# A change to a kernel

A Trainium2 kernel in Tile. Each change is traced through the code before it is run; then its result is given, and at the end why.

## The inputs

From the reference program:

~~~python
kernel_name = 'mk_sandwich_d1_jaxref_r4_2899e7'
_drawn_inputs = setup_inputs
def setup_inputs(seed: int=0):
    np.random.seed(seed)
    _w = jnp.asarray
    def _L0_attn_setup():
        import jax, jax.numpy as jnp
        import numpy as np
        B, S, DIM, HD = (64, 200, 256, 128)
        BASE = 10000.0
        def _rope(t, cos, sin):
            tr = t[..., 0::2]
            ti = t[..., 1::2]
            rr = tr * cos - ti * sin
            ri = tr * sin + ti * cos
            return jnp.stack([rr, ri], axis=-1).reshape(t.shape)
        key = jax.random.key(seed)
        ks = jax.random.split(key, 5)
        x = jax.random.normal(ks[0], (B, S, DIM), jnp.float32)
        si = DIM ** (-0.5)
        so = HD ** (-0.5)
        wq = jax.random.normal(ks[1], (HD, DIM), jnp.float32) * si
        wk = jax.random.normal(ks[2], (HD, DIM), jnp.float32) * si
        wv = jax.random.normal(ks[3], (HD, DIM), jnp.float32) * si
        wo = jax.random.normal(ks[4], (DIM, HD), jnp.float32) * so
        return {'x': x, 'wq': wq, 'wk': wk, 'wv': wv, 'wo': wo}
    _L0_attn_in = _L0_attn_setup()
    def _L0_ffn_setup():
        import jax, jax.numpy as jnp
        import numpy as np
        EPS = 1e-09
        RMS_EPS = 1e-06
        TOP_K = 2
        LOOPS = 2
        def _rmsnorm(x, w):
            var = jnp.mean(x * x, axis=-1, keepdims=True)
            return x * jax.lax.rsqrt(var + RMS_EPS) * w
        def _swiglu(x, w1, w3, w2):
            h = jax.nn.silu(x @ w1) * (x @ w3)
            return h @ w2
        key = jax.random.key(seed)
        ks = jax.random.split(key, 5)
        B, S, D, F, E = (4, 512, 256, 512, 8)
        z = jax.random.normal(ks[0], (B, S, D), dtype=jnp.float32)
        norm_w = jnp.ones((D,), dtype=jnp.float32)
        router_w = jax.random.normal(ks[1], (D, E), dtype=jnp.float32) * 0.02
        w1 = jax.random.normal(ks[2], (E, D, F), dtype=jnp.float32) * 0.02
        w3 = jax.random.normal(ks[3], (E, D, F), dtype=jnp.float32) * 0.02
        w2 = jax.random.normal(ks[4], (E, F, D), dtype=jnp.float32) * 0.02
        return {'z': z, 'norm_w': norm_w, 'router_w': router_w, 'w1': w1, 'w3': w3, 'w2': w2}
    _L0_ffn_in = _L0_ffn_setup()
    _d = {'L0_attn_x': _L0_attn_in['x'], 'L0_attn_wq': _L0_attn_in['wq'], 'L0_attn_wk': _L0_attn_in['wk'], 'L0_attn_wv': _L0_attn_in['wv'], 'L0_attn_wo': _L0_attn_in['wo'], 'L0_ffn_norm_w': _L0_ffn_in['norm_w'], 'L0_ffn_router_w': _L0_ffn_in['router_w'], 'L0_ffn_w1': _L0_ffn_in['w1'], 'L0_ffn_w3': _L0_ffn_in['w3'], 'L0_ffn_w2': _L0_ffn_in['w2']}
    _x0 = _d['L0_attn_x']
    _d['L0_attn_x'] = jax.random.normal(jax.random.fold_in(jax.random.key(seed), 1), (2, 2048, 256), dtype=_x0.dtype)
    del _x0
    return _d
def setup_inputs(seed=0):
    import zlib
    import numpy as np
    out = dict(_drawn_inputs(seed))
    spreads = {'L0_ffn_norm_w': (1.0, 0.6)}
    factors = {'L0_ffn_router_w': 4.253, 'L0_ffn_w1': 3.705, 'L0_ffn_w3': 3.655, 'L0_ffn_w2': 3.656}
    for name, (base, spread) in spreads.items():
        noise = np.random.default_rng([zlib.crc32(name.encode()), seed]).standard_normal(out[name].shape)
        drawn = base * np.exp(spread * noise) if base else spread * noise
        out[name] = jnp.asarray(drawn.astype(out[name].dtype))
    for name, factor in factors.items():
        out[name] = (out[name] * factor).astype(out[name].dtype)
    return out
~~~

## The kernel

This version passes the check below. Parts that the changes do not touch are left out, as marked.

~~~python
import math
from contextlib import ExitStack
import concourse.bass as bass
import concourse.tile as tile
from concourse import mybir
from concourse._compat import with_exitstack
from concourse.masks import make_identity
F32 = mybir.dt.float32
I32 = mybir.dt.int32
AF = mybir.ActivationFunctionType
ALU = mybir.AluOpType
AX = mybir.AxisListType
PSUM = bass.MemoryType.PSUM
DRAM = bass.MemoryType.DRAM
P = 128
G = 4
LN_EPS = 1e-5
RMS_EPS = 1e-6
TOPK_EPS = 1e-9
LOOPS = 2
TOP_K = 2
@with_exitstack
# ... lines 23 to 38 left out
):
    nc = tc.nc
    B, S, D = x.shape
    HD = wq.shape[0]
    E, _, F = w1.shape
    ND = D // P
    NF = F // P
    TB = G * P
    NT = S // P
    NBS = S // TB
    NB = B * NBS
    SCALE = 1.0 / math.sqrt(HD)
    NX = TOP_K * NT + E - 1
    WE = 2 * ND * F + NF * D
    R = D + E + 4
    C_W, C_ID = D, D + E
    xb = x.rearrange("b s d -> (b s) d").rearrange("(n t p) d -> n p t d", t=G, p=P)
    x2 = x.rearrange("b s d -> (b s) d").rearrange("(n t p) d -> n p t d", t=2, p=P)
    ob = out.rearrange("b s d -> (b s) d").rearrange("(n t p) d -> n p t d", t=2, p=P)
    left = dict(side="left")
    right = dict(side="right")
    const = ctx.enter_context(tc.tile_pool(name="const", bufs=1, **left))
    wpool = ctx.enter_context(tc.tile_pool(name="experts", bufs=1, **left))
    small = ctx.enter_context(tc.tile_pool(name="small", bufs=4, **left))
    dram = ctx.enter_context(tc.tile_pool(name="scratch", bufs=1, space=DRAM))
    att_ctx = ctx.enter_context(ExitStack())
    big = att_ctx.enter_context(tc.tile_pool(name="big", bufs=2, **right))
    x1d = [
        [dram.tile([P, 2, D], F32, name=f"x1d{b}_{i}", tag=f"x1d{b}_{i}") for i in range(NT // 2)]
        for b in range(B)
    ]
    zd = [dram.tile([S + P, D], F32, name=f"zd{b}", tag=f"zd{b}") for b in range(B)]
    def zrows(b, i):
        return zd[b][2 * i * P : 2 * (i + 1) * P, :].rearrange("(t p) d -> p t d", p=P)
    xs_d = [
        [dram.tile([NX * P, R], F32, name=f"xs{b}_{l}", tag=f"xs{b}_{l}") for l in range(LOOPS)]
        for b in range(B)
    ]
    ident = const.tile([P, P], F32, name="ident")
    make_identity(nc, ident)
    neg_half = const.tile([P, NT], F32, name="neg_half")
    nc.vector.memset(neg_half, -0.5)
    order = const.tile([P, E, NT], F32, name="order")
    for e in range(E):
        nc.vector.memset(order[:, e, :], float(E - e))
    ones = const.tile([P, P], F32, name="ones")
    nc.vector.memset(ones, 1.0)
    before = const.tile([P, P], F32, name="before")
    nc.gpsimd.affine_select(
        out=before,
        in_=ones,
        pattern=[[1, P]],
# ... lines 91 to 95 left out
    steps = const.tile([P, E, NT], F32, name="steps")
    for t in range(NT):
        nc.vector.memset(steps[:, :, t], float(t * P))
    tiles_i = const.tile([P, NX, E], F32, name="tiles_i")
    for i in range(NX):
        nc.vector.memset(tiles_i[:, i, :], float(i))
    token = const.tile([P, NT, 1], I32, name="token")
    nc.gpsimd.iota(token[:, :, 0], pattern=[[P, NT]], base=0, channel_multiplier=1)
    nw = const.tile([P, D], F32, name="nw")
    csum = const.tile([P, E], F32, name="csum")
    woT = const.tile([P, D + E], F32, name="woT")
    mvs = [const.tile([P, 3, NT, 2], F32, name=f"mvs{b}") for b in range(B)]
    rds = [const.tile([P, 3, NT], F32, name=f"rds{b}") for b in range(B)]
    yw = [const.tile([P, NT, E], F32, name=f"yw{b}") for b in range(B)]
    wr = const.tile([P, ND, E], F32, name="wr")
    p_v = ctx.enter_context(tc.tile_pool(name="values", bufs=2, **left))
    wall = wpool.tile([P, E, WE], F32, name="wall")
    def rsqrt(dst, src, eps):
        n = dst.shape[1]
        v = small.tile([P, G], F32, tag="rs_v", name="rs_v")
        nc.vector.tensor_scalar_add(v[:, :n], src, eps)
        nc.gpsimd.tensor_tensor(dst, v[:, :n], neg_half[:, :n], ALU.pow)
    def ln_stats(src, n, kept=None):
        st = small.tile([P, G, 6], F32, tag="ln_st", name="ln_st")
        if kept is None:
            mv = small.tile([P, G, 2], F32, tag="ln_mv", name="ln_mv")
            rstd = small.tile([P, G], F32, tag="ln_rstd", name="ln_rstd")
        else:
            b, k, t0 = kept
            mv = mvs[b][:, k, t0 : t0 + n, :]
            rstd = rds[b][:, k, t0 : t0 + n]
        for t in range(n):
            nc.vector.bn_stats(st[:, t, :], src[:, t, :])
            nc.vector.bn_aggr(mv[:, t, :], st[:, t, :])
        rsqrt(rstd[:, :n], mv[:, :n, 1], LN_EPS)
        return mv, rstd
    def ln_apply(dst, src, mv, rstd, t):
        nc.vector.tensor_scalar(
            dst, src, mv[:, t, 0:1], rstd[:, t : t + 1], ALU.subtract, ALU.mult
        )
    def load_expert(e):
        a = ND * F
        nc.sync.dma_start(
            out=wall[:, e, :a].rearrange("p (c f) -> p c f", c=ND),
            in_=w1[e].rearrange("(p c) f -> p c f", p=P),
        )
        nc.sync.dma_start(
            out=wall[:, e, a : 2 * a].rearrange("p (c f) -> p c f", c=ND),
            in_=w3[e].rearrange("(p c) f -> p c f", p=P),
        )
        nc.sync.dma_start(
            out=wall[:, e, 2 * a :].rearrange("p (c d) -> p c d", c=NF),
            in_=w2[e].rearrange("(p c) d -> p c d", p=P),
        )
    def load_blocks(dst, rows, i, n):
        w = D // 4
        for b in range(4):
            nc.sync.dma_start(
                out=dst[32 * b : 32 * (b + 1), :].rearrange("t (a d) -> t a d", d=w),
                in_=rows[i * P : (i + n) * P, b * w : (b + 1) * w].rearrange(
                    "(a t) d -> t a d", t=32
                ),
            )
    def turn_blocks(dst, src):
        n = dst.shape[1]
        nc.vector.transpose(
            out=dst.rearrange("p c (a t) -> p a c t", t=32),
            in_=src.rearrange("p (a d c) -> p a c d", a=4, c=n),
        )
    cleared = {}
    def after(i, j):
        info = mybir.DependencyInfo(mybir.DependencyClass.Sync, mybir.DependencyReason.DATA)
        tc.add_manual_dep(i.ins, j.ins.name, info, reason="rows by index")
    class Turn:
        def __init__(self, b, loop):
            self.b, self.loop = b, loop
            self.scattered = []
        def start(self, pool, tag, bufs):
            self.zn = pool.tile([P, NT, R], F32, tag=tag, name="zn", bufs=bufs)
            self.lg = rpool.tile([P, E, NT], F32, tag="lg", name="lg", bufs=2)
            self.rms = rpool.tile([P, NT], F32, tag="rms", name="rms", bufs=2)
            nc.vector.tensor_copy(
                self.zn[:, :, C_ID:].bitcast(I32), token.to_broadcast([P, NT, R - C_ID])
            )
        def load(self, i):
            z = rpool.tile([P, 2, D], F32, tag="z", name="z", bufs=3)
            nc.sync.dma_start(out=z, in_=zrows(self.b, i))
            return z
        def load_blocks(self, i):
            zb = fp.tile([P, 2, ND, P], F32, tag="zb", name="zb", bufs=2)
            load_blocks(zb.rearrange("p a c t -> p (a c t)"), zd[self.b], 2 * i, 2)
            return zb
        def first_logits(self):
            full = [P, NT, E]
            def col(a):
                return a.rearrange("p (t o) -> p t o", o=1).to_broadcast(full)
            mx, my, m1 = (mvs[self.b][:, k, :, 0] for k in range(3))
            rx, ry, r1 = (rds[self.b][:, k, :] for k in range(3))
            sd = rpool.tile([P, NT], F32, tag="fl_sd", name="fl_sd")
            sh = rpool.tile([P, NT], F32, tag="fl_sh", name="fl_sh")
            acc = rpool.tile(full, F32, tag="cum", name="fl_acc")
            tmp = rpool.tile(full, F32, tag="pos", name="fl_tmp")
            ms = rpool.tile([P, NT], F32, tag="fl_ms", name="fl_ms")
            nc.vector.tensor_mul(ms, mvs[self.b][:, 2, :, 1], r1)
            nc.vector.tensor_mul(ms, ms, r1)
            nc.vector.tensor_scalar_add(ms, ms, RMS_EPS)
            nc.gpsimd.tensor_tensor(self.rms, ms, neg_half, ALU.pow)
            nc.vector.scalar_tensor_tensor(
                sd, mvs[self.b][:, 0, :, 1], LN_EPS, rx, ALU.add, ALU.mult
            )
            yield
            nc.vector.tensor_mul(sh, my, ry)
            nc.vector.tensor_tensor(sh, mx, sh, ALU.subtract)
            nc.vector.tensor_tensor(sh, sh, m1, ALU.subtract)
            nc.vector.tensor_tensor(acc, vn[self.b][:, :, HD:], col(sd), ALU.mult)
            nc.vector.tensor_tensor(tmp, yw[self.b], col(ry), ALU.mult)
            yield
            nc.vector.tensor_add(acc, acc, tmp)
            nc.vector.tensor_tensor(
                tmp, csum.rearrange("p (o e) -> p o e", o=1).to_broadcast(full), col(sh), ALU.mult
            )
            nc.vector.tensor_add(acc, acc, tmp)
            nc.vector.tensor_mul(sd, r1, self.rms)
            nc.vector.tensor_tensor(self.lg.rearrange("p e t -> p t e"), acc, col(sd), ALU.mult)
            yield
        def logits(self, pool, tag):
            z, zb = self.load(0), self.load_blocks(0)
            yield
            raw = rpool.tile([P, NT, E], F32, tag="pos", name="raw")
            waiting = None
            for i in range(NT // 2):
                now = z, zb
                if i + 1 < NT // 2:
                    z, zb = self.load(i + 1), self.load_blocks(i + 1)
                sq = fp.tile([P, D], F32, tag="sq", name="sq", bufs=1)
                for t in range(2):
# ... lines 232 to 237 left out
                zT = fp.tile([P, 2, ND, P], F32, tag="zT", name="zT", bufs=2)
                for t in range(2):
                    turn_blocks(zT[:, t], now[1].rearrange("p a c t -> p a (c t)")[:, t])
                if waiting is not None:
                    nc.vector.tensor_copy(raw[:, 2 * i - 2 : 2 * i, :], waiting)
                yield
                pl = pool.tile([P, 2, E], F32, tag=tag, name="pl")
# ... lines 245 to 256 left out
            ms = rpool.tile([P, NT], F32, tag="fl_ms", name="ms")
# ... lines 258 to 266 left out
        def first_of_largest(self, s, tag):
            full = [P, E, NT]
            m = rpool.tile([P, 1, NT], F32, tag=f"{tag}_m", name=f"{tag}_m")
            oh = rpool.tile([P, E, NT], F32, tag=f"{tag}_oh", name=f"{tag}_oh")
            km = rpool.tile([P, 1, NT], F32, tag="km", name="km")
            nc.vector.tensor_reduce(m[:, 0, :], s.rearrange("p e t -> p t e"), AX.X, ALU.max)
            nc.vector.tensor_tensor(oh, s, m.to_broadcast(full), ALU.is_equal)
            nc.vector.tensor_mul(oh, oh, order)
            nc.vector.tensor_reduce(km[:, 0, :], oh.rearrange("p e t -> p t e"), AX.X, ALU.max)
            nc.vector.tensor_tensor(oh, oh, km.to_broadcast(full), ALU.is_equal)
            return m, oh
        def route(self, pool, tag):
            full = [P, E, NT]
            by_t = "p e t -> p t e"
            s = rpool.tile(full, F32, tag="sco", name="sco")
            m = rpool.tile([P, 1, NT], F32, tag="lgm", name="lgm")
# ... lines 283 to 290 left out
            m1, oh1 = self.first_of_largest(s, "t1")
            yield
            s2 = rpool.tile(full, F32, tag="sco2", name="sco2")
            nc.vector.scalar_tensor_tensor(s2, oh1, -2.0, s, ALU.mult, ALU.add)
            m2, oh2 = self.first_of_largest(s2, "t2")
            ch = rpool.tile(full, F32, tag="ch", name="ch")
            nc.vector.tensor_add(ch, oh1, oh2)
            yield
            chf = ch.rearrange("p e t -> p (e t)")
            pc = pool.tile([P, 2, E * NT], F32, tag=tag, name="pc")
            nc.tensor.matmul(pc[:, 0, :], lhsT=before, rhs=chf, start=True, stop=True)
            nc.tensor.matmul(pc[:, 1, :], lhsT=ones, rhs=chf, start=True, stop=True)
            den = rpool.tile([P, 1, NT], F32, tag="den", name="den")
            nc.vector.tensor_add(den, m1, m2)
            nc.vector.tensor_scalar_add(den, den, TOPK_EPS)
            nc.vector.reciprocal(den, den)
            cw = self.zn[:, :, C_W : C_W + E]
            nc.vector.tensor_tensor(s, s, ch, ALU.mult)
            nc.vector.tensor_tensor(
                cw, s.rearrange(by_t), den.rearrange("p o t -> p t o").to_broadcast([P, NT, E]), ALU.mult
            )
            yield
            yield
            cum = rpool.tile(full, F32, tag="cum", name="cum")
            nc.vector.tensor_tensor_scan(
                cum.rearrange("p e t -> p (e t)"), ones[:, : E * NT], pc[:, 1, :], 0.0, ALU.mult, ALU.add
            )
            pos = rpool.tile(full, F32, tag="pos", name="pos")
# ... lines 319 to 321 left out
            )
            nc.vector.tensor_tensor(posf, posf, pc[:, 0, :], ALU.add)
            yield
            first = rpool.tile([P, E], F32, tag="first", name="first")
            num = rpool.tile([P, E, 1], F32, tag="num", name="num")
            nc.vector.memset(first[:, 0:1], 0.0)
            nc.vector.tensor_copy(first[:, 1:], cum[:, : E - 1, NT - 1])
            nc.vector.tensor_tensor(num[:, :, 0], cum[:, :, NT - 1], first, ALU.subtract)
            more = rpool.tile(full, F32, tag="sco2", name="more")
            nc.vector.tensor_tensor(more, num.to_broadcast(full), steps, ALU.is_gt)
            nt = rpool.tile([P, E], F32, tag="nt", name="nt")
            nc.vector.tensor_reduce(nt, more, AX.X, ALU.add)
            yield
            end = rpool.tile([P, 1, E], F32, tag="end", name="end")
            nc.vector.tensor_tensor_scan(
                end[:, 0, :], ones[:, :E], nt, 0.0, ALU.mult, ALU.add
            )
            off = rpool.tile([P, E, 1], F32, tag="off", name="off")
# ... lines 340 to 346 left out
            for k, oh in enumerate((oh1, oh2)):
                nc.vector.tensor_mul(oh, oh, pos)
                pf = rpool.tile([P, NT], F32, tag="pf", name="pf")
                nc.vector.tensor_reduce(pf, oh.rearrange(by_t), AX.X, ALU.add)
                pi = rpool.tile([P, NT], I32, tag=f"row{k}", name=f"row{k}", bufs=2)
# ... lines 352 to 354 left out
            past = rpool.tile([P, NX, E + 1], F32, tag="past", name="past")
# ... lines 356 to 359 left out
            self.of = rpool.tile([P, NX, E], F32, tag="of", name="of", bufs=2)
            nc.vector.tensor_tensor(self.of, past[:, :, :E], past[:, :, 1:], ALU.subtract)
            yield
            ef = rpool.tile([P, NX], F32, tag="ef", name="ef")
            nc.vector.tensor_reduce(ef, past[:, :, 1:E], AX.X, ALU.add)
            self.expert = rpool.tile([P, NX], I32, tag="expert", name="expert", bufs=2)
            nc.vector.tensor_copy(self.expert, ef)
            yield
        def sort(self):
            ahead = [self.load(0), self.load(1)]
            yield
            for i in range(NT // 2):
                z = ahead.pop(0)
                if i + 2 < NT // 2:
                    ahead.append(self.load(i + 2))
                for t in (2 * i, 2 * i + 1):
                    nc.vector.scalar_tensor_tensor(
                        self.zn[:, t, :D],
                        z[:, t % 2, :],
                        self.rms[:, t : t + 1],
                        nw,
                        ALU.mult,
                        ALU.mult,
                    )
                    self.scatter(t)
                    yield
        def scatter(self, t):
            group = f"rows{self.b}_{self.loop}"
            for k in range(2):
                i = nc.gpsimd.indirect_dma_start(
                    out=xs_d[self.b][self.loop],
                    out_offset=bass.IndirectOffsetOnAxis(ap=self.rows[k][:, t : t + 1], axis=0),
                    in_=self.zn[:, t, :],
                    in_offset=None,
                )
                nc.gpsimd.memset(small.tile([1, 1], F32, tag="gap", name="gap"), 0.0)
                tc.declare_no_dep(i.ins, group=group, reason="rows of different pairs")
                tc.add_to_no_dep_group(group, i.ins)
                after(i, cleared[self.b, self.loop])
                self.scattered.append(i)
        def before(self, pool, tag, zn_pool, zn_tag):
            self.start(zn_pool, zn_tag, 2 if zn_tag == "big" else 1)
            if self.loop == 0:
                yield from self.first_logits()
            else:
                yield from self.logits(pool, tag)
            yield from self.route(pool, tag)
            yield from self.sort()
        def finish(self):
            ahead = []
            for i in range(NT // 2 + 2):
                if i < NT // 2:
                    z = self.load(i)
                    x1 = fp.tile([P, 2, D], F32, tag="x1", name="x1", bufs=2)
                    nc.sync.dma_start(out=x1, in_=x1d[self.b][i])
                    ahead.append((z, x1))
                if i >= 2:
                    z, x1 = ahead.pop(0)
                    mv, rstd = ln_stats(z, 2)
                    yield
                    for t in range(2):
                        ln_apply(z[:, t, :], z[:, t, :], mv, rstd, t)
                    nc.gpsimd.tensor_tensor(z, z, x1, ALU.add)
                    nc.sync.dma_start(out=ob[self.b * NT // 2 + i - 2], in_=z)
                yield
    turns = [[Turn(b, loop) for loop in range(LOOPS)] for b in range(B)]
    qkT = []
    vn = []
    with tc.tile_pool(name="proj1", bufs=1, **right) as p1, tc.tile_pool(
        name="proj", bufs=2, **right
    ) as pp, tc.tile_pool(name="proj_t", bufs=3, space=PSUM) as ps_t, tc.tile_pool(
        name="proj_m", bufs=4, space=PSUM
    ) as ps_m:
        wqkvT = p1.tile([P, ND, 3 * HD + E], F32, name="wqkvT")
        wn = []
        for i, w in enumerate((wq, wk, wv)):
            t = p1.tile([P, D], F32, tag=f"wn{i}", name=f"wn{i}")
            nc.scalar.dma_start(out=t, in_=w)
            wn.append(t)
        won = p1.tile([P, ND, HD], F32, name="won")
        nc.scalar.dma_start(out=won, in_=wo.rearrange("(c p) h -> p c h", p=P))
        xs = []
        def load_x(n):
            t = pp.tile([P, G, D], F32, tag="x", name="x", bufs=2)
            nc.sync.dma_start(out=t, in_=xb[n])
            xs.append(t)
        load_x(0)
        cs = p1.tile([P, NT, HD // 2], F32, name="cs")
        sn = p1.tile([P, NT, HD // 2], F32, name="sn")
# ... lines 449 to 451 left out
        nc.scalar.dma_start(
            out=nw, in_=norm_w.rearrange("(o d) -> o d", o=1).to_broadcast([P, D])
        )
        rwn = p1.tile([P, ND, E], F32, name="rwn")
        nc.scalar.dma_start(out=rwn, in_=router_w.rearrange("(c p) e -> p c e", p=P))
        nc.scalar.dma_start(out=wr, in_=router_w.rearrange("(p c) e -> p c e", c=ND))
        nwp = p1.tile([P, ND, 1], F32, name="nwp")
        nwc = p1.tile([P, ND, 1], F32, name="nwc")
        with nc.allow_non_contiguous_dma("norm_w by partitions"):
            nc.scalar.dma_start(out=nwc, in_=norm_w.rearrange("(c p o) -> p c o", p=P, o=1))
            nc.scalar.dma_start(out=nwp, in_=norm_w.rearrange("(p c o) -> p c o", c=ND, o=1))
        nc.vector.tensor_tensor(wr, wr, nwp.to_broadcast([P, ND, E]), ALU.mult)
        for c in range(ND):
            tp = ps_t.tile([P, 3, P], F32, tag="tp", name="tp_w")
            for i in range(3):
                nc.tensor.transpose(tp[:, i, :], wn[i][:, c * P : (c + 1) * P], ident)
            nc.vector.tensor_copy(wqkvT[:, c, : 3 * HD].rearrange("p (i h) -> p i h", i=3), tp)
            nc.vector.tensor_scalar_mul(wqkvT[:, c, 3 * HD :], rwn[:, c, :], nwc[:, c, :])
        tp = ps_t.tile([P, ND, P], F32, tag="tp", name="tp_wo")
        for c in range(ND):
            nc.tensor.transpose(tp[:, c, :], won[:, c, :], ident)
        nc.vector.tensor_copy(woT[:, :D].rearrange("p (c d) -> p c d", c=ND), tp)
        tp = ps_t.tile([P, 2, E], F32, tag="tp", name="tp_wr")
        for c in range(ND):
            nc.tensor.matmul(
                tp[:, 0, :],
                lhsT=won[:, c, :],
                rhs=wqkvT[:, c, 3 * HD :],
                start=(c == 0),
                stop=(c == ND - 1),
# ... lines 482 to 492 left out
        def project(n):
            b, g = divmod(n, NBS)
            if g == 0:
                qkT.append(big.tile([P, 2, S], F32, tag="big", name="qkT"))
                vn.append(p_v.tile([P, NT, HD + E], F32, tag="v", name="v"))
# ... lines 498 to 501 left out
            h = pp.tile([P, G, D], F32, tag="h", name="h", bufs=1)
            for t in range(G):
                ln_apply(h[:, t, :], xt[:, t, :], mv, rstd, t)
            hT = pp.tile([P, ND, TB], F32, tag="hT", name="hT")
            for c in range(ND):
                tp = ps_t.tile([P, G, P], F32, tag="tp", name="tp_h")
# ... lines 508 to 510 left out
            qk = pp.tile([P, G, 2, HD], F32, tag="qk", name="qk")
            for t in range(G):
                ti = g * G + t
                pm = ps_m.tile([P, 3 * HD + E], F32, tag="pm", name="pm")
# ... lines 515 to 523 left out
                tc_ = pp.tile([P, 2, HD // 2, 2], F32, tag="rc", name="rc")
                ts_ = pp.tile([P, 2, HD // 2, 2], F32, tag="rs", name="rs")
# ... lines 526 to 541 left out
        def transpose_qk(n, qk):
            b, g = divmod(n, NBS)
            for j in range(2):
                tp = ps_t.tile([P, G, P], F32, tag="tp", name="tp_qk")
                for t in range(G):
                    nc.tensor.transpose(tp[:, t, :], qk[:, t, j, :], ident)
                nc.any.tensor_copy(
                    qkT[b][:, j, g * TB : (g + 1) * TB].rearrange("p (t s) -> p t s", t=G), tp
                )
        waiting = None
        for n in range(NB):
            qk = project(n)
            if waiting is not None:
                transpose_qk(*waiting)
            waiting = (n, qk)
        transpose_qk(*waiting)
        zero = p1.tile([P, 1, R], F32, name="zero")
        nc.vector.memset(zero, 0.0)
        nc.gpsimd.iota(
            zero[:, :, C_ID].bitcast(I32), pattern=[[0, 1]], base=S, channel_multiplier=1
        )
        for b in range(B):
            nc.sync.dma_start(out=zd[b][S:, :], in_=zero[:, 0, :D])
            for l in range(LOOPS):
                cleared[b, l] = nc.sync.dma_start(
                    out=xs_d[b][l].rearrange("(i p) r -> p i r", p=P),
                    in_=zero.to_broadcast([P, NX, R]),
                )
        for e in range(E):
            load_expert(e)
    rpool = ctx.enter_context(tc.tile_pool(name="route", bufs=1, **left))
    KC = 512
    NKC = S // KC
    QG = 2
    with tc.tile_pool(name="prob", bufs=2 * QG * NKC - 4, **right) as pprob, tc.tile_pool(
        name="probT", bufs=3, **right
    ) as ppt, tc.tile_pool(name="att", bufs=1, **right) as pa, tc.tile_pool(
        name="att_s", bufs=NKC, space=PSUM
    ) as ps_s, tc.tile_pool(name="att_t", bufs=2, space=PSUM) as ps_t, tc.tile_pool(
        name="att_o", bufs=1, space=PSUM
    ) as ps_o:
        def scores(b, qi):
            m4 = small.tile([P, NKC], F32, tag="m4", name="m4")
            chunks = []
            for c in range(NKC):
                sc = ps_s.tile([P, KC], F32, tag="sc", name="sc")
                nc.tensor.matmul(
                    sc,
                    lhsT=qkT[b][:, 0, qi * P : (qi + 1) * P],
                    rhs=qkT[b][:, 1, c * KC : (c + 1) * KC],
                    start=True,
                    stop=True,
                )
                nc.vector.tensor_reduce(m4[:, c : c + 1], sc, AX.X, ALU.max)
                chunks.append(sc)
            nm = small.tile([P, 1], F32, tag="nm", name="nm")
            nc.vector.tensor_reduce(nm, m4, AX.X, ALU.max)
            nc.vector.tensor_scalar_mul(nm, nm, -SCALE)
            pr = []
            s4 = small.tile([P, NKC], F32, tag="s4", name="s4")
            for c in range(NKC):
                pc = pprob.tile([P, KC], F32, tag="pr", name="pr")
                nc.scalar.activation(
                    pc, chunks[c], AF.Exp, bias=nm, scale=SCALE, accum_out=s4[:, c : c + 1]
                )
                pr.append(pc)
            rs = small.tile([P, 1], F32, tag="rsum", name="rsum", bufs=8)
            nc.vector.tensor_reduce(rs, s4, AX.X, ALU.add)
            nc.vector.reciprocal(rs, rs)
            return pr, rs
        def values(b, prs, po, k0, k1):
            for kk in range(k0, k1, 2):
                tp = ps_t.tile([P, 2, QG, P], F32, tag="tp", name="tp_p")
# ... lines 615 to 618 left out
                pt = ppt.tile([P, 2, QG * P], F32, tag="pt", name="pt")
# ... lines 620 to 632 left out
        def attention_out(b, q0, prs, po):
            i2 = q0 // QG
            xr = pa.tile([P, QG, D], F32, tag="xr", name="xr")
            nc.sync.dma_start(out=xr, in_=x2[b * NT // 2 + i2])
            oT = pa.tile([P, QG * P], F32, tag="oT", name="oT")
            nc.scalar.copy(oT, po)
            y = pa.tile([P, QG, D + E], F32, tag="y", name="y")
            for i, (_, rs) in enumerate(prs):
                py = ps_o.tile([P, D + E], F32, tag="py" if i == 0 else "po", name="py")
# ... lines 642 to 656 left out
        tiles = [(b, q) for b in range(B) for q in range(NT)]
        ready = [scores(*tiles[i]) for i in range(QG)]
        first = turns[0][0].before(ps_o, "py", big, "big")
        for i in range(0, len(tiles), QG):
            b, q0 = tiles[i]
            prs, ready = ready, []
            po = ps_o.tile([P, QG * P], F32, tag="po", name="po")
            for j in range(QG):
                if i + QG + j < len(tiles):
                    ready.append(scores(*tiles[i + QG + j]))
                values(b, prs, po, j * NT // QG, (j + 1) * NT // QG)
                if b == 1:
                    for _ in range(3):
                        next(first, None)
            attention_out(b, q0, prs, po)
        assert next(first, None) is None
    att_ctx.close()
    fp = ctx.enter_context(tc.tile_pool(name="ffn", bufs=2, **right))
    ps_h = ctx.enter_context(tc.tile_pool(name="ffn_h", bufs=2, space=PSUM))
    ps_y = ctx.enter_context(tc.tile_pool(name="ffn_y", bufs=2, space=PSUM))
    ps_r = ctx.enter_context(tc.tile_pool(name="ffn_r", bufs=2, space=PSUM))
    A = ND * F
    AHEAD = 6
    LAG = 5
    class Job:
        def __init__(self, turn, i):
            self.turn, self.i = turn, i
        def load(self, other):
            n = 1 if other is None else 2
            rows = xs_d[self.turn.b][self.turn.loop]
            xb = fp.tile([P, 2, D], F32, tag="xb", name="xb", bufs=4)
            xw = fp.tile([P, 2, R - D], F32, tag="xw", name="xw", bufs=8)
            load_blocks(xb[:, :n, :].rearrange("p a d -> p (a d)"), rows, self.i, n)
            nc.sync.dma_start(
                out=xw[:, :n, :],
                in_=rows[self.i * P : (self.i + n) * P, D:].rearrange("(a p) d -> p a d", p=P),
            )
            for k, job in enumerate((self, other)[:n]):
                job.xb, job.xw = xb[:, k, :], xw[:, k, :]
        def turned(self):
            self.xT = fp.tile([P, ND, P], F32, tag="xT", name="xT", bufs=4)
            turn_blocks(self.xT, self.xb)
        def weights(self):
            self.w = small.tile([P, 1], F32, tag="w", name="w", bufs=4)
            pick = small.tile([P, E], F32, tag="pick", name="pick")
            nc.vector.tensor_tensor_reduce(
                out=pick,
                in0=self.xw[:, :E],
                in1=self.turn.of[:, self.i, :],
                op0=ALU.mult,
                op1=ALU.add,
                scale=1.0,
                scalar=0.0,
                accum_out=self.w,
            )
        def hidden(self):
            self.e = nc.tensor.value_load(
                self.turn.expert[0:1, self.i : self.i + 1], min_val=0, max_val=E - 1
            )
            p1 = ps_h.tile([P, F], F32, tag="p1", name="p1")
            p3 = ps_h.tile([P, F], F32, tag="p3", name="p3")
            for j, ps in enumerate((p1, p3)):
                for c in range(ND):
                    o = j * A + c * F
                    nc.tensor.matmul(
                        ps,
                        lhsT=self.xT[:, c, :],
                        rhs=wall[:, bass.ds(self.e, 1), o : o + F].rearrange("p o f -> p (o f)"),
                        start=(c == 0),
                        stop=(c == ND - 1),
                    )
            self.a = fp.tile([P, F], F32, tag="a", name="a")
            nc.scalar.activation(self.a, p1, AF.Silu)
            self.p3 = p3
        def gate(self):
            g = fp.tile([P, F], F32, tag="g", name="g", bufs=3)
            nc.vector.tensor_tensor(g, self.a, self.p3, ALU.mult)
            self.gd = dram.tile([P, F], F32, tag="gd", name="gd", bufs=4)
            nc.sync.dma_start(out=self.gd, in_=g)
        def hidden_back(self):
            self.gb = fp.tile([P, F], F32, tag="gb", name="gb", bufs=3)
            w = F // 4
            for b in range(4):
                nc.sync.dma_start(
                    out=self.gb[32 * b : 32 * (b + 1), :].rearrange("t (a d) -> t a d", d=w),
                    in_=self.gd[:, b * w : (b + 1) * w].rearrange("(a t) d -> t a d", t=32),
                )
        def turn_hidden(self):
            self.gT = fp.tile([P, NF, P], F32, tag="gT", name="gT", bufs=3)
            turn_blocks(self.gT, self.gb)
        def mix(self):
            py = ps_y.tile([P, D], F32, tag="y", name="py")
            for f in range(NF):
                o = 2 * A + f * D
                nc.tensor.matmul(
                    py,
                    lhsT=self.gT[:, f, :],
                    rhs=wall[:, bass.ds(self.e, 1), o : o + D].rearrange("p o d -> p (o d)"),
                    start=(f == 0),
                    stop=(f == NF - 1),
                )
            y = fp.tile([P, D], F32, tag="y", name="y", bufs=3)
            nc.scalar.mul(y, py, self.w)
            nc.gpsimd.indirect_dma_start(
                out=zd[self.turn.b],
                out_offset=bass.IndirectOffsetOnAxis(
                    ap=self.xw[:, E : E + 1].bitcast(I32), axis=0
                ),
                in_=y,
                in_offset=None,
                compute_op=ALU.add,
            )
    seq = [turns[b][loop] for loop in range(LOOPS) for b in range(B)]
    jobs = [Job(turn, i) for turn in seq for i in range(NX)]
    n = len(jobs)
    def load(m):
        if m < n and jobs[m].i % 2 == 0:
            jobs[m].load(jobs[m + 1] if jobs[m].i + 1 < NX else None)
    beside = iter(())
    with tc.manual_schedule():
        for m in range(AHEAD):
            load(m)
        for m in range(2):
            jobs[m].turned()
        for m in range(n + LAG):
            k, i = divmod(m, NX)
            if k < len(seq):
                if i == (0 if k == 0 else LAG + 2):
                    if k + 1 < len(seq):
                        beside = seq[k + 1].before(ps_r, "r", fp, "zn")
                    else:
                        beside = seq[k - 1].finish()
            if 0 <= m - 1 < n:
                jobs[m - 1].gate()
            if 0 <= m - LAG:
                jobs[m - LAG].weights()
                jobs[m - LAG].mix()
            next(beside, None)
            if 0 <= m - 2 < n:
                jobs[m - 2].hidden_back()
            if 0 <= m - 3 < n:
                jobs[m - 3].turn_hidden()
            load(m + AHEAD)
            if m + 2 < n:
                jobs[m + 2].turned()
            if m < n:
                jobs[m].hidden()
            next(beside, None)
            if i == NX - 1 and k < len(seq):
                for _ in beside:
                    pass
        for _ in seq[-1].finish():
            pass
def _rope_tables(seq, hd):
    import numpy as np
    inv_freq = np.float32(1.0) / np.float32(10000.0) ** (
        np.arange(0, hd, 2, dtype=np.float32) / np.float32(hd)
    )
    ang = np.zeros((seq, hd // 2), np.float32)
    ang[1:] = np.arange(seq - 1, dtype=np.float32)[:, None] * inv_freq[None, :]
    def by_tile(a):
        return np.ascontiguousarray(a.reshape(seq // P, P, hd // 2).transpose(1, 0, 2))
    return by_tile(np.cos(ang)), by_tile(np.sin(ang))
_INS = [
    "L0_attn_x",
# ... lines 822 to 831 left out
def kernel(**inputs):
# ... lines 833 to 837 left out
    _, seq, _ = inputs["L0_attn_x"].shape
    arrays["rope_cos"], arrays["rope_sin"] = _rope_tables(seq, inputs["L0_attn_wq"].shape[0])
    args = [
        nc.dram_tensor(name, a.shape, mybir.dt.from_np(a.dtype), kind="ExternalInput").ap()
        for name, a in arrays.items()
    ]
    args.append(
        nc.dram_tensor("out_0", inputs["L0_attn_x"].shape, F32, kind="ExternalOutput").ap()
# ... lines 846 to 851 left out
~~~

## The check

Each version is built for the chip and then run in the instruction-level simulator with its race detector on. The run must end, and the outputs must be finite and agree with the reference within bounds. A version can fail by a data race, a semaphore race, a deadlock, NaN or inf, wrong values, a read of memory that it has not written, or a refusal by the build. The simulator fills memory that was never written with NaN and refuses most reads of bytes that still belong to an earlier tile. Tile gives a tile its slot at its first write; tiles of one tag take their slots in the order in which the code first writes them, while other ready work may be reordered; a deadlock over slots is found when the kernel is built. The race detector takes semaphore waits and drains, with what follows from them, as order. Queue order serves between TensorE's matmuls and transposes, except in the row-tile case below; on another engine it does not order a compute instruction's write after an earlier compute instruction's read, whatever the distance. It also counts as data races, when nothing orders them, two engines on one PSUM bank and 32-partition quadrant, reads included; two matmuls from different row tiles of one tiling mode into one bank and quadrant; and two Pool instructions in which different Q7 cores both read or both write the same 16 partitions, the cores being counted from each operand's start partition. A wait on an engine's compute instruction covers its earlier compute instructions. Most reads of SBUF or PSUM bytes last written under another tensor's name are refused, padding included.

## Change 1, to the kernel above

~~~diff
--- before.py
+++ after.py
@@ -108,7 +108,8 @@
     rds = [const.tile([P, 3, NT], F32, name=f"rds{b}") for b in range(B)]
     yw = [const.tile([P, NT, E], F32, name=f"yw{b}") for b in range(B)]
     wr = const.tile([P, ND, E], F32, name="wr")
-    p_v = ctx.enter_context(tc.tile_pool(name="values", bufs=2, **left))
+    p_v = att_ctx.enter_context(tc.tile_pool(name="values", bufs=2, **right))
+    xw = [const.tile([P, NT, E], F32, name=f"xw{b}") for b in range(B)]
     wall = wpool.tile([P, E, WE], F32, name="wall")
     def rsqrt(dst, src, eps):
         n = dst.shape[1]
@@ -129,24 +130,28 @@
             nc.vector.bn_aggr(mv[:, t, :], st[:, t, :])
         rsqrt(rstd[:, :n], mv[:, :n, 1], LN_EPS)
         return mv, rstd
+    def ln_bias(mv, rstd, n):
+        nb = small.tile([P, G], F32, tag="ln_nb", name="ln_nb")
+        nc.vector.scalar_tensor_tensor(
+            nb[:, :n], mv[:, :n, 0], -1.0, rstd[:, :n], ALU.mult, ALU.mult
+        )
+        return nb
     def ln_apply(dst, src, mv, rstd, t):
         nc.vector.tensor_scalar(
             dst, src, mv[:, t, 0:1], rstd[:, t : t + 1], ALU.subtract, ALU.mult
         )
+    def spread(dst, src, n):
+        w = 32 * n
+        for b in range(4):
+            nc.sync.dma_start(
+                out=dst[32 * b : 32 * (b + 1)],
+                in_=src[w * b : w * (b + 1)].rearrange("(c q) f -> q c f", q=32),
+            )
     def load_expert(e):
         a = ND * F
-        nc.sync.dma_start(
-            out=wall[:, e, :a].rearrange("p (c f) -> p c f", c=ND),
-            in_=w1[e].rearrange("(p c) f -> p c f", p=P),
-        )
-        nc.sync.dma_start(
-            out=wall[:, e, a : 2 * a].rearrange("p (c f) -> p c f", c=ND),
-            in_=w3[e].rearrange("(p c) f -> p c f", p=P),
-        )
-        nc.sync.dma_start(
-            out=wall[:, e, 2 * a :].rearrange("p (c d) -> p c d", c=NF),
-            in_=w2[e].rearrange("(p c) d -> p c d", p=P),
-        )
+        spread(wall[:, e, :a].rearrange("p (c f) -> p c f", c=ND), w1[e], ND)
+        spread(wall[:, e, a : 2 * a].rearrange("p (c f) -> p c f", c=ND), w3[e], ND)
+        spread(wall[:, e, 2 * a :].rearrange("p (c d) -> p c d", c=NF), w2[e], NF)
     def load_blocks(dst, rows, i, n):
         w = D // 4
         for b in range(4):
@@ -160,7 +165,7 @@
         n = dst.shape[1]
         nc.vector.transpose(
             out=dst.rearrange("p c (a t) -> p a c t", t=32),
-            in_=src.rearrange("p (a d c) -> p a c d", a=4, c=n),
+            in_=src.rearrange("p (a c d) -> p a c d", a=4, c=n),
         )
     cleared = {}
     def after(i, j):
@@ -207,7 +212,7 @@
             nc.vector.tensor_mul(sh, my, ry)
             nc.vector.tensor_tensor(sh, mx, sh, ALU.subtract)
             nc.vector.tensor_tensor(sh, sh, m1, ALU.subtract)
-            nc.vector.tensor_tensor(acc, vn[self.b][:, :, HD:], col(sd), ALU.mult)
+            nc.vector.tensor_tensor(acc, xw[self.b], col(sd), ALU.mult)
             nc.vector.tensor_tensor(tmp, yw[self.b], col(ry), ALU.mult)
             yield
             nc.vector.tensor_add(acc, acc, tmp)
@@ -310,7 +315,6 @@
                 cw, s.rearrange(by_t), den.rearrange("p o t -> p t o").to_broadcast([P, NT, E]), ALU.mult
             )
             yield
-            yield
             cum = rpool.tile(full, F32, tag="cum", name="cum")
             nc.vector.tensor_tensor_scan(
                 cum.rearrange("p e t -> p (e t)"), ones[:, : E * NT], pc[:, 1, :], 0.0, ALU.mult, ALU.add
@@ -406,21 +410,34 @@
             yield from self.route(pool, tag)
             yield from self.sort()
         def finish(self):
-            ahead = []
-            for i in range(NT // 2 + 2):
+            work = {}
+            for i in range(NT // 2 + 5):
+                j = i - 4
+                if j >= 0 and j in work:
+                    z, x1, mv, rstd = work.pop(j)
+                    nc.vector.tensor_tensor(z, z, x1, ALU.add)
+                    nc.sync.dma_start(out=ob[self.b * NT // 2 + j], in_=z)
+                j = i - 3
+                if j in work:
+                    z, x1, mv, rstd = work[j]
+                    nb = ln_bias(mv, rstd, 2)
+                    for t in range(2):
+                        nc.scalar.activation(
+                            z[:, t, :],
+                            z[:, t, :],
+                            AF.Identity,
+                            bias=nb[:, t : t + 1],
+                            scale=rstd[:, t : t + 1],
+                        )
+                j = i - 2
+                if j in work:
+                    work[j] = (*work[j], *ln_stats(work[j][0], 2))
                 if i < NT // 2:
-                    z = self.load(i)
-                    x1 = fp.tile([P, 2, D], F32, tag="x1", name="x1", bufs=2)
+                    z = fp.tile([P, 2, D], F32, tag="zf", name="zf", bufs=4)
+                    nc.sync.dma_start(out=z, in_=zrows(self.b, i))
+                    x1 = fp.tile([P, 2, D], F32, tag="x1", name="x1", bufs=4)
                     nc.sync.dma_start(out=x1, in_=x1d[self.b][i])
-                    ahead.append((z, x1))
-                if i >= 2:
-                    z, x1 = ahead.pop(0)
-                    mv, rstd = ln_stats(z, 2)
-                    yield
-                    for t in range(2):
-                        ln_apply(z[:, t, :], z[:, t, :], mv, rstd, t)
-                    nc.gpsimd.tensor_tensor(z, z, x1, ALU.add)
-                    nc.sync.dma_start(out=ob[self.b * NT // 2 + i - 2], in_=z)
+                    work[i] = z, x1
                 yield
     turns = [[Turn(b, loop) for loop in range(LOOPS)] for b in range(B)]
     qkT = []
@@ -454,12 +471,12 @@
         )
         rwn = p1.tile([P, ND, E], F32, name="rwn")
         nc.scalar.dma_start(out=rwn, in_=router_w.rearrange("(c p) e -> p c e", p=P))
-        nc.scalar.dma_start(out=wr, in_=router_w.rearrange("(p c) e -> p c e", c=ND))
+        spread(wr, router_w, ND)
         nwp = p1.tile([P, ND, 1], F32, name="nwp")
         nwc = p1.tile([P, ND, 1], F32, name="nwc")
         with nc.allow_non_contiguous_dma("norm_w by partitions"):
             nc.scalar.dma_start(out=nwc, in_=norm_w.rearrange("(c p o) -> p c o", p=P, o=1))
-            nc.scalar.dma_start(out=nwp, in_=norm_w.rearrange("(p c o) -> p c o", c=ND, o=1))
+            spread(nwp, norm_w.rearrange("(d o) -> d o", o=1), ND)
         nc.vector.tensor_tensor(wr, wr, nwp.to_broadcast([P, ND, E]), ALU.mult)
         for c in range(ND):
             tp = ps_t.tile([P, 3, P], F32, tag="tp", name="tp_w")
@@ -573,13 +590,15 @@
     KC = 512
     NKC = S // KC
     QG = 2
-    with tc.tile_pool(name="prob", bufs=2 * QG * NKC - 4, **right) as pprob, tc.tile_pool(
+    with tc.tile_pool(name="prob", bufs=2 * QG * NKC - 5, **right) as pprob, tc.tile_pool(
         name="probT", bufs=3, **right
     ) as ppt, tc.tile_pool(name="att", bufs=1, **right) as pa, tc.tile_pool(
         name="att_s", bufs=NKC, space=PSUM
     ) as ps_s, tc.tile_pool(name="att_t", bufs=2, space=PSUM) as ps_t, tc.tile_pool(
         name="att_o", bufs=1, space=PSUM
     ) as ps_o:
+        for b in range(B):
+            nc.vector.tensor_copy(xw[b], vn[b][:, :, HD:])
         def scores(b, qi):
             m4 = small.tile([P, NKC], F32, tag="m4", name="m4")
             chunks = []
@@ -681,6 +700,7 @@
     class Job:
         def __init__(self, turn, i):
             self.turn, self.i = turn, i
+            self.first = self.second = None
         def load(self, other):
             n = 1 if other is None else 2
             rows = xs_d[self.turn.b][self.turn.loop]
@@ -731,16 +751,20 @@
         def gate(self):
             g = fp.tile([P, F], F32, tag="g", name="g", bufs=3)
             nc.vector.tensor_tensor(g, self.a, self.p3, ALU.mult)
-            self.gd = dram.tile([P, F], F32, tag="gd", name="gd", bufs=4)
-            nc.sync.dma_start(out=self.gd, in_=g)
+            if self.second is None:
+                gd = self.first.gd
+            else:
+                gd = self.gd = dram.tile([2 * P, F], F32, tag="gd", name="gd", bufs=4)
+            nc.sync.dma_start(out=gd[:P] if self.second is not None else gd[P:], in_=g)
         def hidden_back(self):
-            self.gb = fp.tile([P, F], F32, tag="gb", name="gb", bufs=3)
+            gb = fp.tile([P, 2, F], F32, tag="gb", name="gb", bufs=2)
             w = F // 4
             for b in range(4):
                 nc.sync.dma_start(
-                    out=self.gb[32 * b : 32 * (b + 1), :].rearrange("t (a d) -> t a d", d=w),
+                    out=gb[32 * b : 32 * (b + 1)].rearrange("t k (a d) -> t (k a) d", d=w),
                     in_=self.gd[:, b * w : (b + 1) * w].rearrange("(a t) d -> t a d", t=32),
                 )
+            self.gb, self.second.gb = gb[:, 0, :], gb[:, 1, :]
         def turn_hidden(self):
             self.gT = fp.tile([P, NF, P], F32, tag="gT", name="gT", bufs=3)
             turn_blocks(self.gT, self.gb)
@@ -755,8 +779,10 @@
                     start=(f == 0),
                     stop=(f == NF - 1),
                 )
+            self.py = py
+        def add(self):
             y = fp.tile([P, D], F32, tag="y", name="y", bufs=3)
-            nc.scalar.mul(y, py, self.w)
+            nc.scalar.mul(y, self.py, self.w)
             nc.gpsimd.indirect_dma_start(
                 out=zd[self.turn.b],
                 out_offset=bass.IndirectOffsetOnAxis(
@@ -769,44 +795,50 @@
     seq = [turns[b][loop] for loop in range(LOOPS) for b in range(B)]
     jobs = [Job(turn, i) for turn in seq for i in range(NX)]
     n = len(jobs)
+    for m in range(0, n, 2):
+        jobs[m].second, jobs[m + 1].first = jobs[m + 1], jobs[m]
     def load(m):
         if m < n and jobs[m].i % 2 == 0:
             jobs[m].load(jobs[m + 1] if jobs[m].i + 1 < NX else None)
+    def slot(m, beside):
+        if 0 <= m - 1 < n:
+            jobs[m - 1].gate()
+        if 0 <= m - LAG - 1:
+            jobs[m - LAG - 1].add()
+        next(beside, None)
+        if 0 <= m - 3 < n and (m - 3) % 2 == 0:
+            jobs[m - 3].hidden_back()
+        if 0 <= m - 4 < n:
+            jobs[m - 4].turn_hidden()
+        load(m + AHEAD)
+        if m + 2 < n:
+            jobs[m + 2].turned()
+        if m < n:
+            jobs[m].hidden()
+        if 0 <= m - LAG < n:
+            jobs[m - LAG].weights()
+            jobs[m - LAG].mix()
+        next(beside, None)
+    ctx.enter_context(tc.manual_schedule())
     beside = iter(())
-    with tc.manual_schedule():
-        for m in range(AHEAD):
-            load(m)
-        for m in range(2):
-            jobs[m].turned()
-        for m in range(n + LAG):
-            k, i = divmod(m, NX)
-            if k < len(seq):
-                if i == (0 if k == 0 else LAG + 2):
-                    if k + 1 < len(seq):
-                        beside = seq[k + 1].before(ps_r, "r", fp, "zn")
-                    else:
-                        beside = seq[k - 1].finish()
-            if 0 <= m - 1 < n:
-                jobs[m - 1].gate()
-            if 0 <= m - LAG:
-                jobs[m - LAG].weights()
-                jobs[m - LAG].mix()
-            next(beside, None)
-            if 0 <= m - 2 < n:
-                jobs[m - 2].hidden_back()
-            if 0 <= m - 3 < n:
-                jobs[m - 3].turn_hidden()
-            load(m + AHEAD)
-            if m + 2 < n:
-                jobs[m + 2].turned()
-            if m < n:
-                jobs[m].hidden()
-            next(beside, None)
-            if i == NX - 1 and k < len(seq):
-                for _ in beside:
-                    pass
-        for _ in seq[-1].finish():
-            pass
+    for m in range(AHEAD):
+        load(m)
+    for m in range(2):
+        jobs[m].turned()
+    for m in range(n + LAG + 1):
+        k, i = divmod(m, NX)
+        if k < len(seq):
+            if i == (0 if k == 0 else LAG + 3):
+                if k + 1 < len(seq):
+                    beside = seq[k + 1].before(ps_r, "r", fp, "zn")
+                else:
+                    beside = seq[k - 1].finish()
+        slot(m, beside)
+        if i == NX - 1 and k < len(seq):
+            for _ in beside:
+                pass
+    for _ in seq[-1].finish():
+        pass
 def _rope_tables(seq, hd):
     import numpy as np
     inv_freq = np.float32(1.0) / np.float32(10000.0) ** (
~~~

### Trace

**1. Inventory of the hunks.**
- `p_v` moves from `ctx`/left to `att_ctx`/right; two `xw` const tiles (512 B each) are added.
- `ln_bias` adds tag `ln_nb`. `spread` replaces the `(p c)` loads of `wall`, `wr` and `nwp`.
- `turn_blocks` reads `(a c d)` where it read `(a d c)`.
- `first_logits` reads `xw[self.b]`. One `yield` goes from `route`.
- `finish` becomes four stages over tags `zf` and `x1`, bufs 4, with an ACT Identity and a vector add.
- `prob` drops from 12 to 11 buffers. `xw` is copied from `vn` before attention.
- Jobs are paired: `gd` is [2P, F] and `gb` is [P, 2, F], bufs 2. `mix` is split into `mix` and `add`.
- The loop becomes `slot`, with later stages, a start at `LAG + 3`, and `n + LAG + 1` trips.

**2. Does the new feature order agree on both matmul sides?** `load_blocks` puts `rows[32a+t, 64b+x]` at partition 32b+t, block a. With x = 32c+d, the transpose puts it at partition 32b+d, chunk c, token 32a+t. `spread` with n=2 puts source row 64b+32c+q at partition 32b+q, chunk c. These are equal. For the hidden side w=128, and `spread` with NF=4 gives 128b+32c+q, equal again. `wr` and `nwp` use the same n=2 map, so their product pairs matching features. `wqkvT` keeps its own `(c p)` map with `nwc`.

**3. Are the new DMA patterns legal?** Each `spread` writes 32 whole partitions through dim 0, with c and f inside the row. The one-element rows of `nwp` stay inside `allow_non_contiguous_dma`. In `hidden_back`, `t k (a d) -> t (k a) d` has strides k=512 and a=128 with four a's, so k and a merge. The source has eight a's over 256 rows, and a=4..7 are the second job's rows. The shapes match at [32, 8, 128].

**4. Does pairing survive the odd NX?** NX = 2·16+7 = 39 and n = 156, which is even. Job 38 pairs with job 39, the next turn's first. Job 38 writes `gd[:P]` in slot 39, job 39 writes `gd[P:]` in slot 40, and `hidden_back(38)` runs in slot 41. `hidden(39)` in slot 39 follows the drain of `beside` in slot 38. The last pair: gate(155) in slot 156, hidden_back(154) in 157, turn_hidden(155) in 159, mix(155) in 160, add(155) in 161. The range ends at 161, so no index reaches 156 and both halves of `gd` are always written first.

**5. Do slots run out under manual order?**
- `gb`: pair j is written in slot j+3 and read in j+4 and j+5. The third pair comes in j+7, so two suffice.
- `gT`: written in j+4, read in j+5, three buffers.
- `py`: mix in j+5, add in j+6 ahead of the next mix.
- `w`: the same span, four buffers.
- job `xw`, bufs 8: across a turn boundary, load of job 41 in slot 35 reuses the tile of jobs 26 and 27. add(27) ran in slot 33.
- `xb`, bufs 4: the reused tile holds jobs no later than L-6 at slot L-6, and those are already turned.
- `p3` of m is read by gate in slot m+1, with two buffers.

All of these releases precede the reusing write in code order.

**6. Do routing and the FFN keep their order through DRAM?** Turn 2 reads `zd[0]`. Its `before` starts in slot 39+8 = 47, and turn 0's last add is in slot 38+6 = 44. `finish` of turn 2 starts in slot 125, after add(116) in slot 122. `of`, bufs 2: weights of job 38 is in slot 43, ahead of the next `before`.

**7. Is the sort complete before the first load of the next turn?** That load is in slot 33 of a turn. With the start at 8, 25 full slots give 50 `next` calls, and one more precedes the load: 51, against 53 before. `sort` has 17 yields and printed `route` has 7. `logits` prints 1 plus one per each of 8 trips; lines 245-256 and 258-266 are left out. With two per trip and a few hidden ones, the total is about 46. It would have to exceed 51 while the old count stayed within 53. Parts of `logits` and `route` are not printed, so this remains a small risk. Turn 1 starts in slot 0 and has 67 calls.

**8. Can 11 `pr` buffers deadlock?** The prologue takes 8. In the loop the next `scores` wants 4 more, so its fourth Exp must wait for one release. `values(…, 0, 8)` is later in code but reads only the old eight tiles, and its transposes need neither the blocked Exp nor its row sum. This phase is outside `manual_schedule`, and other ready work may move ahead. After the first half, chunks 0 and 1 of both old tiles are free; the sixteenth tile again waits only on old values. The `po` slot waits on the previous `attention_out`, whose inputs are complete. The printed lines show no cycle, though the body of `values` is partly left out.

**9. Space.**
Attention, in bytes: const about 9312, wall 98304, small about 1920, route about 16256, `big` 2·17152 = 34304, values 17408, prob 22528, probT 6144, att 5184. The total is 211360 of about 212,800. Against the passing version it is +1024 and about +128, less 2048, so it shrinks.
Projection: 9312+98304+1920+34304+17408+16640+32768 = 210656, with about 2,200 left; left-out tiles could only add to that.
FFN: left 125792 plus about 83456 = 209248; values' 17408 has gone.
PSUM counts are unchanged.

**10. `xw` and the pool move.** `vn` is filled in projection, its tail columns included as the old `first_logits` read them. The copies stand before any generator step and before `att_ctx.close()`. Turn 1 later reads `xw[1]`, a const tile under its own name. The `xw` inside `Job.load` is local. On the right side values sits above `big`, and later pools nest above it.

**11. `finish`.** At i=0 only a load runs. At i=4, tile 0 is added, stored and popped, then tile 4 is loaded, so four buffers are exact. At i=12, j=8 is absent from `work`. Stats come at i=2, `nb` and Identity at i=3: rstd·z − mean·rstd, equal to the old `ln_apply`. ScalarE takes [P,1] bias and scale in SBUF. The add moves from Pool to vector with both inputs in SBUF from partition 0. Small stats tiles live one trip, with four buffers. Tile supplies the cross-engine waits.

**12. Weighing.** No certain fault was met. What remains is the yield count of step 7 (wrong values), the tight projection space, and the 11-buffer pool. The riskiest new access is the paired read of `gd`, closed by `if 0 <= m - 3 < n and (m - 3) % 2 == 0`, which comes one slot after the odd job's gate. The forecast is a pass.

Verdict before the run: it passes the check (chance of passing: 84 in 100).

### Result

The version passed the check. It also gave the right result on a Trainium2 chip.

## Why change 1 passed

A near version deadlocked:

~~~text
DeadlockException: Deadlock detected!
Tile zf_10673 (needed by I-10674, InstDMACopy from kernel.py::417) is waiting for a slot of tag 'zf' (without tag= or offset=, a tile's tag is its name) of pool 'ffn' (bufs=4); all of that tag's slots are held by zf_10546, zf_10591, zf_10603, zf_10646.
If the tiles on a line above must be live at the same time, raise bufs= for their tag or give some of them another tag.
  line 879, in kernel: with tile.TileContext(nc) as tc:
~~~

From that version to this one:

~~~diff
--- before.py
+++ after.py
@@ -413,10 +413,4 @@
             work = {}
             for i in range(NT // 2 + 5):
-                if i < NT // 2:
-                    z = fp.tile([P, 2, D], F32, tag="zf", name="zf", bufs=4)
-                    nc.sync.dma_start(out=z, in_=zrows(self.b, i))
-                    x1 = fp.tile([P, 2, D], F32, tag="x1", name="x1", bufs=4)
-                    nc.sync.dma_start(out=x1, in_=x1d[self.b][i])
-                    work[i] = z, x1
                 j = i - 4
                 if j >= 0 and j in work:
@@ -439,4 +433,10 @@
                 if j in work:
                     work[j] = (*work[j], *ln_stats(work[j][0], 2))
+                if i < NT // 2:
+                    z = fp.tile([P, 2, D], F32, tag="zf", name="zf", bufs=4)
+                    nc.sync.dma_start(out=z, in_=zrows(self.b, i))
+                    x1 = fp.tile([P, 2, D], F32, tag="x1", name="x1", bufs=4)
+                    nc.sync.dma_start(out=x1, in_=x1d[self.b][i])
+                    work[i] = z, x1
                 yield
     turns = [[Turn(b, loop) for loop in range(LOOPS)] for b in range(B)]
~~~

The tightest place is `finish` with four `zf` slots. Load i is used again at i+2 (`ln_stats`), i+3 (`AF.Identity`) and i+4 (add and store). In trip 4 the code does `work.pop(j)` with j = 0, adds and stores tile 0, and only then writes tile 4 by `nc.sync.dma_start(out=z, in_=zrows(self.b, i))`. Four tiles are live, and `bufs=4` is exact; `x1` follows the same count.

The near version differs only in having the load block first. In trip 4 tiles 0 to 3 are then held while the fifth is first written, and tile 0's last readers stand later in the code. The message says this: `zf_10673`, needed by I-10674 (an `InstDMACopy`), waits while four `zf` tiles hold all slots. That they are tiles 0 to 3 of one `finish` is likely; the message gives no index. Both versions run this code under `tc.manual_schedule()`, which likely keeps code order on each engine. The store that last reads tile 0 is issued by `nc.sync`, as the load is, and stands behind it, so the release cannot move ahead.

The deciding rule is the message's: a tile waits when all slots of its tag are held. The older `finish` also loaded first, but its lag was two trips, so three `z` tiles met `bufs=3`. Its `x1` had only `bufs=2` for three tiles and still passed: the last reader of `x1` was the Pool add, which likely could run while the `nc.sync` load waited.

The trace in hindsight. Step 11 decided it: "At i=4, tile 0 is added, stored and popped, then tile 4 is loaded, so four buffers are exact", which is the order that the near version breaks. Step 12 named the paired `gd` read as riskiest instead; its slot count recounts correctly.

The recounts hold: 51 against 53 `next` calls, 162 trips, 83456 bytes for the FFN pool. Step 7's "about 46" rests on left-out lines of `logits` and a guess, and step 8 partly on the left-out body of `values`. Step 9's route and small totals can be formed from the printed lines.

The pass settles, for this build and these inputs, the doubts over yield count, projection space and the 11-buffer pool.

To carry over. When a staged generator under a manual schedule gets deeper, count the live tiles of each tag at the trip where the first slot is reused. With `bufs` equal to the lag, put the last use and store of the oldest tile before the new load, above all where the store and the load are issued by the same engine.
